# A change to a kernel

A Trainium2 kernel in raw Bass. Each change is traced through the code before it is run; then its result is given, and at the end why.

## The inputs

The reference program's inputs, by name, type and shape:

~~~text
x: float32 [1250, 1024]
src: int32 [40000]
dst: int32 [40000]
L0_gnn_W1: float32 [1024, 1024]
L0_gnn_b1: float32 [1024]
L0_gnn_gamma: float32 [1024]
L0_gnn_beta: float32 [1024]
L0_gnn_W2: float32 [1024, 1024]
L0_gnn_b2: float32 [1024]
L0_mix_Wq: float32 [1024, 1024]
L0_mix_Wk: float32 [1024, 1024]
L0_mix_Wv: float32 [1024, 1024]
L0_mix_proj: float32 [64, 256]
L0_mix_Wo: float32 [1024, 1024]
L0_mix_bo: float32 [1024]
L0_ffn_Wr: float32 [8, 1024]
L0_ffn_W1: float32 [8, 512, 1024]
L0_ffn_W2: float32 [8, 1024, 256]
~~~

## The kernel

This version passes the check below. Parts that the changes do not touch are left out, as marked.

~~~python
from contextlib import ExitStack
import numpy as np
import concourse.bass as bass
from concourse import mybir
F32 = mybir.dt.float32
F32R = mybir.dt.float32r
BF16 = mybir.dt.bfloat16
F16 = mybir.dt.float16
I16 = mybir.dt.int16
I32 = mybir.dt.int32
U32 = mybir.dt.uint32
ALU = mybir.AluOpType
ACT = mybir.ActivationFunctionType
AX = mybir.AxisListType
N, D = 1250, 1024
T = 125
NT = N // T
ROWS = (slice(0, 112), slice(112, T))
LAND = 16 * len(ROWS)
KD = D // 128
CW = 418
NP = 3 * CW
NE = 40000
CH = 125
NCH = NE // CH
GC = 4
NG = NCH // GC
SPAN = 24
KW = NT * SPAN
NPD = 1280
KEY_STEP = 2048
ROUND_OFF = 12582912.0
HEADS, DH, FEAT = 16, 64, 256
PAIRS = HEADS // 2
EXP, FF = 8, 256
BN_EPS, LN_EPS, ATT_EPS = 1e-5, 1e-5, 1e-8
COMBOS = ((0, 0), (0, 1), (1, 0))
def slab_steps():
    s = []
    for p in range(PAIRS):
        s += [("K", p), ("Q", p)]
    s += [("O", f) for f in range(KD)]
    s += [("H", 1, f) for f in range(KD)] + [("H", 2, f) for f in range(KD)]
    return s
SLABS = slab_steps()
SLAB = {k: n for n, k in enumerate(SLABS)}
ROWS_AT = SLAB[("H", 2, 0)]
CHUNKS = ((0, 4), (4, 7), (7, 9), (9, 10))
LAST = len(CHUNKS) - 1
# ... lines 50 to 62 left out
WITHIN = groups_within()
LN_TILES = ((0, 1), (1, 2), (2, 4), (4, 6), (6, 8), (8, 10))
PARTS = {0: (), 1: (5,), 4: (3, 4, 6, 7), 6: (2, 3, 5, 6)}
V_PARTS = {1: (7,), 2: (5, 7), 3: (2, 5, 7)}
NDX = 4
def steps():
    def with_split(key, then=[], copied=4):
        n = SLAB[key] + 1
        o = [("P", n)] if n < len(SLABS) else []
        inside, behind = WITHIN[key][:4], WITHIN[key][4:]
        o += [("EO", g) for g in inside] + [("E", g) for g in inside[:copied]] + then
        return o + [("E", g) for g in inside[copied:]] + [("EO", g) for g in behind] + [key]
# ... lines 75 to 80 left out
        part = dict(zip(g, V_PARTS[len(g)])) if g else {}
# ... lines 82 to 120 left out
    for layer in (1, 2):
# ... lines 122 to 127 left out
                o.append(("P", ROWS_AT + t - KD + 4))
            if layer == 2 and t == KD - 1:
                o += [("P", ROWS_AT + 4), ("P", ROWS_AT + 5)]
            o.append(("Z", layer, t))
            if layer == 2 and t == 0:
                o.append(("HT", KD - 1))
            if layer == 2 and t == 1:
                o.append(("P", ROWS_AT + 1))
        for f in range(KD if layer == 1 else 0):
            o += with_split(("H", layer, f))
            if f == 4:
                o.append(("ZP", 2, 0))
            if f:
                o.append(("HT", f - 1))
    o += [("P", ROWS_AT + 6), ("P", ROWS_AT + 7)]
    in_front = {6: [("RT", 0), ("RK", 0)], 7: [("PX", 0), ("RW", 0), ("RX", 0), ("SL", 0)],
                8: [("RT", 1), ("RK", 1), ("RW", 1), ("RX", 1)], NT - 1: [("NA", NT - 1)]}
    for i in range(NT):
        o += in_front.get(i, [])
        if i:
            o.append(("FT", i - 1))
        if i == 8:
            o += [("PX", 1), ("SL", 1)]
        o += [("N", i), ("LN2", i)]
        if i == NT - 1:
            o.append(("R", 2))
        o.append(("FL", i))
        if i in (5, 7):
            o.append(("R", (i - 5) // 2))
    o += [("RT", 2), ("RK", 2), ("RW", 2), ("FT", NT - 1), ("PX", 2), ("RX", 2), ("SL", 2),
          ("R", LAST), ("RK", LAST), ("RW", LAST), ("PX", LAST), ("RX", LAST), ("SL", LAST)]
    return o
ORDER = steps()
INNER = {("XT", i) for i in range(1, NT)} | {("AT", p, 1) for p in range(PAIRS - 1)}
INNER |= {("FT", i) for i in range(NT - 1)}
AMID = {(6, 3): ("RT", 0), (7, 3): ("PX", 0), (8, 1): ("RT", 1), (8, 6): ("PX", 1)}
PSUM_KINDS = {"DG", "DT", "Z", "H", "HT", "XT", "V", "K", "Q", "KK", "QP", "AT",
              "O", "OT", "N", "FT", "R", "RT", "PX"}
ACT_KINDS = PSUM_KINDS - {"OT", "PX", "DG", "DT", "Q", "N"} | {"P", "ZP", "KC", "S", "RH", "LNB", "MP", "RP", "QE", "WV", "VL"}
DVE_KINDS = {"ZP", "Z", "P", "XT", "WV", "VL", "K", "QE", "KK", "S", "QP", "RC", "RH", "OT", "N", "DN", "DT",
             "FL", "FT", "RK", "RX", "SL", "MP", "RP"}
def numbered(kinds, order=ORDER):
    return {k: n + 1 for n, k in enumerate(k for k in order if k[0] in kinds)}
FULL = numbered(PSUM_KINDS)
ACTED = numbered(ACT_KINDS)
DVED = numbered(DVE_KINDS)
def places_of():
    place, before, last, turn = {}, {}, {}, 0
# ... lines 176 to 185 left out
        elif k[0] in ("R", "RT"):
# ... lines 187 to 192 left out
        before[k] = last.get(place[k])
        last[place[k]] = k
    return place, before
SLOT, BEFORE = places_of()
RT_ = 105
NRT = 4
CAP = NRT * RT_
ROUNDS = -(-N // CAP)
LIST = ROUNDS * CAP
HALVES = FF // 128
WS = 2 * HALVES
NFL = 2
NWS = EXP * WS
# ... lines 206 to 220 left out
ROUND = round_steps()
WIDE = numbered({"XE", "OUT"}, ROUND)
NARROW = numbered({"GA", "VA"}, ROUND)
R_FULL = numbered({"XE", "OUT", "GA", "VA"}, ROUND)
R_ACT = numbered({"WP", "W2P", "XE", "GA", "VA", "OUT"}, ROUND)
R_DVE = numbered({"WP", "W2P", "XE", "VA"}, ROUND)
WIDE_KEYS, NARROW_KEYS = list(WIDE), list(NARROW)
def build(nc, x, src_cols, dst_cols, dst_groups, slabs, wv, w1, w2, wr, proj, feat_rows, consts, turns, tie,
          iota, keys, eye, pe, blank, before, list_blank, tokens, expert_at, b2_rows, out):
    ctx = ExitStack()
    with ctx:
        sem = lambda name: ctx.enter_context(nc.semaphore(name))
        small = lambda name, shape, dt=F32: ctx.enter_context(nc.sbuf_tensor(name, shape, dt))
        ident = small("ident", [128, 128])
        onesf = small("onesf", [128, 128])
        ones_r = small("ones_r", [128, 128], F32R)
# ... lines 237 to 253 left out
        def at(name, off, shape, dt=F32):
            return nc.alloc_sbuf_tensor_at(name, shape, dt, offset=base + off)
        BIG = 2 * KD * NP * 4
# ... lines 257 to 260 left out
        R = BIG + 24576
# ... lines 262 to 279 left out
        oh_key = [at(f"oh_key{s}", R + 40480 + 1920 * s, [T, GC, KW], BF16) for s in range(2)]
        lane = at("lane", R + 92640, [T, T], F16)
        key_iota = at("key_iota", R + 101248, [T, KW], I16)
        oh_src = [at(f"oh_src{s}", R + 88032 + 1024 * s, [T, GC, 128], BF16) for s in range(2)]
        src_lo = at("src_lo", R + 90080, [CH, NCH])
        key_rel = at("key_rel", R + 91360, [CH, NCH])
        stage = [at(f"stage{s}", (R + 93056, R + 94016, R + 44320)[s], [T, KW]) for s in range(3)]
        raw = [at(f"raw{s}", R + (50176, 80896)[s], [T, CW, NT]) for s in range(2)]
        mixt = at("mixt", R + 75776, [128, NP])
        turn_no = at("turn_no", R + 45280, [128, NG])
        xw = [at(f"xw{n}", R + 66912 + 320 * n, [128, NG]) for n in range(4)]
        xs1 = [at(f"xs1_{n}", R + 69152 + 32 * n, [128, 1]) for n in range(6)]
        upto = bases[:, NG:2 * NG]
        xi = base_i[0:1, NG:NG + 3]
        x_src = at("x_src", R + 69440, [T, GC])
        x_key = at("x_key", R + 69472, [T, GC])
        adj = at("adj", R, [T, NT, NP], F32R)
        XS = R + 50176
        xs_raw = [at(f"xs_raw{s}", XS + 5120 * s, [T, NT, 128]) for s in range(2)]
        xs_p = [[at(f"xs_{'hl'[q]}{s}", XS + 10240 + 10240 * s + 5120 * q, [T, NT, 128], F32R)
                 for q in range(2)] for s in range(2)]
        ZT = XS + 30720
        ztmp = [at(f"ztmp{s}", ZT + 5024 * s, [128, NP]) for s in range(2)]
        htmp = [at(f"htmp{s}", ZT + 5024 * s, [128, NP]) for s in range(2)]
# ... lines 304 to 306 left out
        mixn = [at(f"mixn{s}", (R + 70656, R + 85920)[s], [T, NT, 128]) for s in range(2)]
# ... lines 308 to 345 left out
        counts = at("counts", R + 97056, [T, len(CHUNKS) * EXP], F16)
# ... lines 347 to 367 left out
        slot = [ctx.enter_context(nc.psum_tensor(f"slot{s}", [128, 1536], F32)) for s in range(2)]
        kvb = ctx.enter_context(nc.psum_tensor("kvb", [128, 512], F32))
        lsb = ctx.enter_context(nc.psum_tensor("lsb", [128, 512], F32))
        wide = [ps_[:, 0:1024] for ps_ in slot]
        sums = slot + [lsb, kvb]
        group_sum = [lsb[:T, 0:KW], kvb[:T, 0:KW]]
        narrow = [slot[0][:, 1024:1024 + CAP], slot[1][:, 1024:1024 + CAP], kvb[:, :CAP]]
        xn_d = nc.dram_tensor("xn_d", [N, D], F32, kind="Internal").ap()
        v_d = nc.dram_tensor("v_d", [N, D], F32, kind="Internal").ap()
        h_d = nc.dram_tensor("h_d", [KD, T, NT * 128], F32, kind="Internal").ap()
        adj_d = nc.dram_tensor("adj_d", [T, NPD, NT], F32, kind="Internal").ap()
        mix_d = nc.dram_tensor("mix_d", [N, D], F32, kind="Internal").ap()
        at_d = nc.dram_tensor("at_d", [KD, 2, 128, NP], F32, kind="Internal").ap()
        list_d = nc.dram_tensor("list_d", [EXP * LIST, 2], F32, kind="Internal").ap()
        flat_d = nc.dram_tensor("flat_d", [N + CAP, D], F32, kind="Internal").ap()
# ... lines 383 to 439 left out
        mix_stored = [sem(f"mix_stored{s}") for s in range(2)]
# ... lines 441 to 473 left out
        psum_full = sem("psum_full")
        slot_free = [sem(f"slot_free{s}") for s in range(2)]
        act_done = sem("act_done")
        dve_done = sem("dve_done")
# ... lines 478 to 481 left out
        def chunks(ap):
            return ap.rearrange("p (q c) -> p q c", c=CW)
        def cols(ps, rows_=128):
            return ps[:rows_, :].rearrange("p (q c) -> p q c", c=512)[:, :, :CW]
        def blocks(ps, n, w, rows_):
            return ps[:rows_, :n * 128].rearrange("p (j c) -> p j c", c=128)[:, :, :w]
        def qp(q, p, h):
            return (qp_end if p == PAIRS - 1 and h == 1 else qp_p)[q]
        def v_cols(v):
            return v.rearrange("p j (h c) -> p j h c", c=64)[:, :, 0:3:2, :]
        def kk_bank(k):
            return slot[SLOT[k]][:T, 512 * (k[2] % 3):512 * (k[2] % 3) + 2 * FEAT]
        def tiles_in(n):
            return len(range(n, NT, NDX))
        block = ctx.enter_context(nc.Block())
        @block.sync
        def _(sp):
            def spread(to, from_, sem_):
                for part in ROWS:
                    sp.dma_start(to[part], from_[part]).then_inc(sem_, 16)
            def load_x(i):
                spread(dx[i % NDX][:, :], x[T * i:T * i + T, :], x_landed[i])
            def load_wv(kt):
                sp.dma_start(wv_raw[kt][:, :], wv[kt]).then_inc(wv_landed[kt], 16)
            def load_v(p):
                heads = v_d.rearrange("(j p) (f c) -> f p j c", p=T, c=DH)
                for h in range(2):
                    spread(v_raw[:, :, 128 * h:128 * h + DH], heads[2 * p + h], v_landed)
            load_x(0)
            sp.dma_start(ident[:, :], consts).then_inc(ident_in, 16)
            for kt in range(4):
                load_wv(kt)
# ... lines 514 to 527 left out
            for h in range(2):
                sp.dma_start(proj_raw[own[h], :], proj
                             ).then_inc(proj_landed, 16)
            def load_xs(layer, t):
                s = t % 2
                if layer == 1:
                    spread(xs_raw[s][:, :, :], xn_d.rearrange("(j p) (f c) -> f p j c", p=T, c=128)[t],
                           xs_landed[s])
                else:
                    sp.wait_ge(h_stored, LAND * (t + 1))
                    spread(xs_raw[s][:, :, :].rearrange("p j c -> p (j c)"), h_d[t], xs_landed[s])
            def load_raw(h):
                spread(raw[h % 2][:, :, :].rearrange("p d j -> p (d j)"),
                       adj_d[:, CW * h:CW * h + CW, :].rearrange("p d j -> p (d j)"), raw_landed[h % 2])
            def load_pe(t):
                spread(pes[:, :, :].rearrange("p j c -> p (j c)"), pe[t], pe_landed)
            def load_xm(i):
                spread(xm[i % 2][:, :], mix_d[T * i:T * i + T, :], xm_landed[i % 2])
                spread(x_t[i % 2][:, :], x[T * i:T * i + T, :], xm_landed[i % 2])
            def load_att(t):
                for q in range(2):
                    sp.dma_start(big[q][:, t, :].bitcast(F32), at_d[t, q]).then_inc(at_landed[t], 16)
            def load_ws(m):
                sp.dma_start(ws_raw[m % 4][:, :], w1[m]).then_inc(ws_landed[m % 4], 16)
            def load_w2(e):
                sp.dma_start(w2_raw[:, :, :].rearrange("p a c -> p (a c)"), w2[e]).then_inc(w2_landed, 16)
            for k in ORDER:
                if k[0] == "LNB":
                    i = k[1]
                    sp.wait_ge(act_done, ACTED[k])
                    spread(xn_d[T * i:T * i + T, :], dx[i % NDX][:, :], xn_stored[i % NDX])
                elif k[0] == "XT":
# ... lines 560 to 564 left out
                elif k[0] == "V":
                    i = k[1]
                    sp.wait_ge(act_done, ACTED[k])
                    spread(v_d[T * i:T * i + T, :], vs[i % 2][:, :], v_stored[i % 2])
                    if i == NT - 1:
# ... lines 570 to 584 left out
                elif k == ("RP", 0):
                    sp.wait_ge(act_done, ACTED[k])
                    sp.wait_ge(dve_done, DVED[k])
                    load_raw(2)
                elif k == ("RP", 2):
                    sp.wait_ge(act_done, ACTED[k])
                    sp.wait_ge(dve_done, DVED[k])
                    for n in range(NDX):
# ... lines 593 to 609 left out
                elif k[0] == "HT":
                    sp.wait_ge(act_done, ACTED[k])
                    spread(h_d[k[1]],
                           hout[:, :], h_stored)
# ... lines 614 to 623 left out
                    sp.wait_ge(dve_done, DVED[k])
                    if p < PAIRS - 1:
                        for q in range(2):
                            sp.dma_start(at_d[p, q], att_p[q][:, :].bitcast(F32)).then_inc(att_stored, 16)
                    if p == PAIRS - 2:
                        for t in range(3, p):
                            load_att(t)
                        sp.wait_ge(att_stored, 32 * (PAIRS - 1))
                        load_att(p)
                elif k[0] == "OT":
                    f = k[1]
                    sp.wait_ge(dve_done, DVED[k])
                    spread(mix_d.rearrange("(j p) (f c) -> f p j c", p=T, c=128)[f], mixn[f // (KD - 1)][:, :, :],
                           mix_stored[f // (KD - 1)])
                elif k == ("N", 0):
                    sp.wait_ge(psum_full, FULL[("Z", 2, KD - 1)])
                    sp.wait_ge(dve_done, DVED[("Z", 2, KD - 1)])
                    sp.wait_ge(mix_stored[0], LAND * (KD - 1))
                    sp.wait_ge(mix_stored[1], LAND)
                    load_xm(0)
                    spread(b2b[:, :], b2_rows, b2_landed)
                    load_xm(1)
                    sp.dma_start(tie_t[:, :], tie).then_inc(const_in, 16)
# ... lines 647 to 684 left out
        def _(pool):
            pool.memset(onesf[:, :], 1.0).then_inc(memset_done, 1)
            pool.memset(ones_r[:, :].bitcast(F32), 1.0).then_inc(memset_done, 1)
            pool.memset(eps[:, :], LN_EPS).then_inc(memset_done, 1)
            pool.memset(wr_p[0][:, :].bitcast(F32), 0.0)
# ... lines 690 to 714 left out
            with pool.Fori(0, items) as r:
                pool.wait_ge(x_copied, r + 2)
                pool.sem_inc(x_listed, 1)
                first = pool.value_load(xi[:, 1:2], min_val=0, max_val=NPD - SPAN)
                pool.dma_start(adj_d[:, bass.ds(first, SPAN), :].rearrange("p d j -> p (d j)"), stage[0][:, :],
                               accum_op=ALU.add).then_inc(x_added, 16)
                pool.wait_ge(x_added, r * 16 + 16)
                pool.sem_inc(x_ended, 1)
            pool.sem_inc(adj_complete, 1)
            pool.wait_ge(list_cleared, 16)
            for c, (a, b) in enumerate(CHUNKS):
                pool.wait_ge(spots_ready, c + 1)
                for j in range(a, b):
                    for w in range(2):
                        pool.indirect_dma_start(list_d, bass.IndirectOffsetOnAxis(ap=spots[:, 2 * j + w:2 * j + w + 1], axis=0),
                                                rec[:, j, w, :], None).then_inc(listed, 16)
            pool.wait_ge(listed, 32 * NT)
            pool.sem_inc(lists_free, 1)
            pool.wait_ge(blanks_in, 32)
# ... lines 734 to 740 left out
                def gather(e):
                    pool.wait_ge(list_landed[e], r * 16 + 16)
                    if e >= 2:
                        pool.wait_ge(expert_full, r * len(R_FULL) + R_FULL[("XE", e - 2, NRT - 1)])
                    pool.sem_inc(pool_passed, 1)
                    for i in range(NRT):
                        pool.indirect_dma_start(xg[e % 2][:, i, :], None, flat_d,
                                                bass.IndirectOffsetOnAxis(ap=lists[:, e, i, 0:1].bitcast(U32), axis=0)
                                                ).then_inc(gathered[e % 2][i], 16)
# ... lines 750 to 764 left out
        def _(act):
            links = [0]
            def link(ins):
                links[0] += 1
                ins.then_inc(achain, 1)
                act.wait_ge(achain, links[0])
            def done(k, ins, free=True):
                ins.then_inc(act_done, 1)
            copy = lambda o, i, **kw: act.activation(o, i, ACT.Copy, **kw)
            for k in ORDER:
# ... lines 775 to 793 left out
                elif kind == "LNB":
                    i = k[1]
                    act.wait_ge(rstd_ready, 1 + [a <= i < b for a, b in LN_TILES].index(True))
                    x_ = dx[i % NDX][:, :]
                    act.activation(x_, x_, ACT.Identity, bias=nmean[:, i:i + 1],
# ... lines 799 to 830 left out
                elif kind == "O":
                    f = k[1]
                    act.wait_ge(*((psum_full, FULL[("OT", f - 1)]) if f else (rows_in, 16)))
                    act.activation(chunks(mixt[:, :]), cols(ps), ACT.Identity, bias=boc[:, f:f + 1]
                                   ).then_inc(act_done, 1)
                elif kind == "ZP":
                    _, layer, t = k
                    act.wait_ge(xs_scaled, (layer - 1) * KD + t + 1)
                    if t >= 2:
                        act.wait_ge(psum_full, FULL[("Z", layer, t - 2)])
                    if layer == 1 and t == 1:
                        act.wait_ge(mix_stored[0], LAND * (KD - 1))
                    copy(xs_p[t % 2][0][:, :, :], xs_raw[t % 2][:, :, :]).then_inc(act_done, 1)
                elif kind == "Z":
                    _, layer, t = k
                    act.wait_ge(z_scaled, (layer - 1) * KD + t + 1)
                    copy(big[0][:, t, :], ztmp[t % 2][:, :]).then_inc(act_done, 1)
                elif kind == "P":
# ... lines 849 to 853 left out
                    if part >= 2:
                        act.wait_ge(psum_full, FULL[("Z", 2, KD - 2 if part < 4 else KD - 1)]) if part > 2 else None
                        copy(rows_p[part][0], slab_raw[n % 2][:, :]).then_inc(act_done, 1)
                        continue
# ... lines 858 to 960 left out
                def full(k):
                    act.wait_ge(expert_full, r * len(R_FULL) + R_FULL[k])
# ... lines 963 to 1005 left out
        def _(dve):
            links = [0]
            def link(ins):
                links[0] += 1
                ins.then_inc(chain, 1)
                dve.wait_ge(chain, links[0])
            def tt(o, a, b, op):
                return dve.tensor_tensor(o, a, b, op)
            def ts(o, a, s1, op0, s2=None, op1=None):
                return dve.tensor_scalar(o, a, s1, s2, op0, op1) if op1 is not None else \
                    dve.tensor_scalar(o, a, s1, None, op0)
            def newton(res, v, root, n, rows_, tmp):
                a, b = tmp[:rows_, 0:n], tmp[:rows_, n:2 * n]
                link(dve.reciprocal(a, root))
                link(tt(b, a, a, ALU.mult))
                link(tt(b, b, v, ALU.mult))
                link(ts(b, b, -0.5, ALU.mult, 1.5, ALU.add))
                return tt(res, a, b, ALU.mult)
            def find_bases():
                dve.wait_ge(edges_in, 16)
                link(dve.tensor_copy(grp_f[:, :], grp_i[:, :]))
                dve.tensor_reduce(gmm[:, 0:1], grp_f[:, :], AX.X, ALU.min)
                link(dve.tensor_reduce(gmm[:, 1:2], grp_f[:, :], AX.X, ALU.max))
                dve.wait_ge(ident_in, 16)
                ts(mins[:, 0:NG], ident[:NG, :NG], gmm[:, 0:1], ALU.mult)
                ts(mins[:, NG:2 * NG], ident[:NG, :NG], gmm[:, 1:2], ALU.mult).then_inc(mins_ready, 1)
            def find_keys():
                dve.wait_ge(bases_full, 1)
# ... lines 1034 to 1071 left out
                    def x_link(ins):
                        x_links[0] += 1
                        ins.then_inc(x_chain, 1)
                        dve.wait_ge(x_chain, r * 15 + x_links[0])
# ... lines 1076 to 1099 left out
            for k in ORDER:
# ... lines 1101 to 1143 left out
                    dve.wait_ge(psum_full, FULL[("V", NT - 1)])
                    count_items()
                elif kind == "XD":
                    dve.wait_ge(e_full, NG)
                    extra_items()
                elif kind == "RP":
                    h = k[1]
                    dve.wait_ge(raw_landed[h % 2], LAND * (h // 2 + 1))
                    o = CW * h
                    dve.tensor_copy(adj[:, NT // 2:, o:o + CW], raw[h % 2][:, :, NT // 2:].rearrange("p d j -> p j d")
                                    ).then_inc(dve_done, 1)
                elif kind == "DG":
                    dve.wait_ge(psum_full, u)
                    ts(chunks(ztmp[0][:, :]), cols(ps), 1.0, ALU.max).then_inc(deg_ready, 1)
                elif kind == "DN":
                    dve.wait_ge(deg_sqrt, 1)
                    dve.wait_ge(deg_ready, 1)
                    link(dve.reciprocal(ztmp[1][:, :], dinv_b[:, :]))
                    link(tt(dinv_b[:, :], ztmp[1][:, :], ztmp[1][:, :], ALU.mult))
                    link(tt(dinv_b[:, :], dinv_b[:, :], ztmp[0][:, :], ALU.mult))
# ... lines 1164 to 1173 left out
                elif kind == "ZP":
# ... lines 1175 to 1182 left out
                    tt(raw_, raw_, dinv[:, :].unsqueeze(2).to_broadcast([T, NT, 128]), ALU.mult
                       ).then_inc(xs_scaled, 1)
                    dve.wait_ge(act_done, ACTED[k])
                    tt(xs_p[s_][1][:, :, :], raw_, xs_p[s_][0][:, :, :].bitcast(F32), ALU.subtract
                       ).then_inc(dve_done, 1)
                elif kind == "Z":
# ... lines 1189 to 1191 left out
                    if layer == 1 and t == 1:
                        dve.wait_ge(mix_stored[1], LAND)
                    tt(chunks(ztmp[t % 2][:, :]), cols(ps), chunks(dinv_b[:, :]), ALU.mult).then_inc(z_scaled, 1)
                    dve.wait_ge(act_done, ACTED[k])
                    tt(big[1][:, t, :], ztmp[t % 2][:, :], big[0][:, t, :].bitcast(F32), ALU.subtract
                       ).then_inc(dve_done, 1)
                elif kind == "P":
                    n = k[1]
                    dve.wait_ge(act_done, ACTED[k])
                    if n >= ROWS_AT + 2:
                        hi, lo = rows_p[n - ROWS_AT]
# ... lines 1203 to 1224 left out
                elif kind in ("XT", "FT"):
                    i = k[1]
                    dve.wait_ge(act_done, ACTED[k])
                    tt(big[1][:, :, T * i:T * i + T], blocks(ps, KD, T, 128),
                       big[0][:, :, T * i:T * i + T].bitcast(F32), ALU.subtract).then_inc(dve_done, 1)
                elif kind == "WV":
                    hi, lo = wv_p[k[1]]
                    dve.wait_ge(act_done, ACTED[k])
                    tt(lo, wv_raw[k[1]][:, :], hi.bitcast(F32), ALU.subtract).then_inc(dve_done, 1)
                elif kind == "VL":
                    dve.wait_ge(act_done, ACTED[k])
                    tt(v_cols(v_p[1][:, :, :]), v_cols(v_raw[:, :, :]),
                       v_cols(v_p[0][:, :, :].bitcast(F32)), ALU.subtract).then_inc(dve_done, 1)
                elif kind in ("K", "QE"):
                    parts = k_s if kind == "K" else q_s
                    ps = sums[SLOT[(kind[0], k[1])]]
                    for h in (0, 1) if kind == "K" else k[2:]:
                        dve.wait_ge(*((half_made, k[1] + 1) if kind == "K" and h == 0 else (act_done, ACTED[k])))
                        ins = tt(chunks(parts[h][own[1 - h], :]), cols(ps)[own[h]],
                                 chunks(parts[h][own[h], :].bitcast(F32)), ALU.subtract)
                    ins.then_inc(dve_done, 1)
                elif kind == "KK":
                    dve.wait_ge(act_done, ACTED[k])
                    dve.scalar_tensor_tensor(
                        out=kk_p[k[2] % 3][1][:, :], in0=kk_bank(k), scalar=0.0,
                        in1=kk_p[k[2] % 3][0][:, :].bitcast(F32), op0=ALU.max, op1=ALU.subtract
                    ).then_inc(dve_done, 1)
                elif kind == "S":
                    dve.wait_ge(act_done, ACTED[k])
                    tt(s_p[1][:, :, :, :].rearrange("p h f c -> p (h f c)"), lsb[:, :],
                       s_p[0][:, :, :, :].bitcast(F32).rearrange("p h f c -> p (h f c)"), ALU.subtract
                       ).then_inc(dve_done, 1)
                elif kind == "MP":
                    dve.wait_ge(act_done, ACTED[k])
                    for h in range(2):
                        ts(proj_l[h][own[1 - h], :], proj_raw[own[1 - h], :], 0.0, ALU.mult)
                        ins = tt(proj_l[h][own[h], :], proj_raw[own[h], :], proj_h[own[h], :].bitcast(F32), ALU.subtract)
                    ins.then_inc(dve_done, 1)
                elif kind == "QP":
                    dve.wait_ge(act_done, ACTED[k])
                    dve.scalar_tensor_tensor(
                        out=chunks(qp(1, k[1], k[2])[:, k[3], :]), in0=cols(ps), scalar=0.0,
# ... lines 1267 to 1274 left out
                elif kind == "RC":
# ... lines 1276 to 1278 left out
                    link(dve.reciprocal(nrm[:, :], nrm[:, :]))
                    dve.wait_ge(act_done, ACTED[("AT", p, 1)])
                    tt(num[:, :], num[:, :], nrm[:, :], ALU.mult).then_inc(dve_done, 1)
                elif kind == "RH":
                    p = k[1]
                    dve.wait_ge(act_done, ACTED[k])
                    if 0 < p < PAIRS - 1:
                        dve.wait_ge(att_stored, 32 * p)
# ... lines 1287 to 1416 left out
                def acted(k):
                    dve.wait_ge(expert_act, r * len(R_ACT) + R_ACT[k])
# ... lines 1419 to 1451 left out
        def _(ten):
            def free_slot(k):
                before = BEFORE[k]
                if before:
                    if before[0] == "H" and before[1] == 1:
                        ten.wait_ge(h_biased, before[2] + 1)
                    elif before[0] == "DG":
                        ten.wait_ge(deg_ready, 1)
                    elif before[0] == "Q":
                        ten.wait_ge(dve_done, DVED[("QE", before[1], 1)])
                    elif before[0] == "AT" and before[2] == 0:
                        ten.wait_ge(act_done, ACTED[before])
                        ten.wait_ge(nrm_low, before[1] + 1)
                    elif before[0] == "PX":
                        ten.wait_ge(dve_done, DVED[("SL", before[1])])
                    elif before[0] in LAST_READER_DVE:
                        if before[0] == "Z":
                            ten.wait_ge(z_scaled, (before[1] - 1) * KD + before[2] + 1)
                        else:
                            ten.wait_ge(dve_done, DVED[before])
                    else:
                        ten.wait_ge(act_done, ACTED[before])
            def group_product(g):
                ten.wait_ge(e_made, g + 1)
                if g >= 2:
                    ten.wait_ge(e_copied, g - 1)
                for j in range(GC):
                    mm = ten.matmul(group_sum[g % 2], oh_src[g % 2][:, j, 0:T],
                                    oh_key[g % 2][:, j, :], start=(j == 0), stop=(j == GC - 1), skip_group_check=True)
                mm.then_inc(e_full, 1)
            def router_product(k):
# ... lines 1483 to 1485 left out
                first = T * a - (T * (b - a)) % 2
                ten.wait_ge(dve_done, DVED[("FT", b - 1)])
                if k[1] == LAST:
                    for kt in range(KD):
# ... lines 1490 to 1501 left out
            def logit_transposes(k):
                a, b = CHUNKS[k[1]]
                ten.wait_ge(act_done, ACTED[("R", k[1])])
                free_slot(k)
                for j in range(b - a):
                    mm = ten.transpose(kvb[:T, 2 * EXP * j:2 * EXP * j + 2 * EXP], lgt[:, T * j:T * j + T],
                                       ident[:2 * EXP, :2 * EXP])
                mm.then_inc(psum_full, 1)
# ... lines 1510 to 1527 left out
                if c == LAST:
                    for j in range(a, b):
                        mm = ten.matmul(kvb[:T, 384:384 + EXP], before_t[:, T:], sel[:, EXP * j:EXP * j + EXP],
                                        start=False, stop=(j == b - 1), skip_group_check=True)
                for j in range(a, b - 1):
                    mm = ten.matmul(to[:, EXP * (j + 1 - a):].rearrange("p (j e) -> p j e", e=EXP), before_t[:, T:],
                                    sel[:, EXP * j:EXP * j + EXP].unsqueeze(1).to_broadcast([T, b - 1 - j, EXP]),
                                    start=False, stop=(j == b - 2), skip_group_check=True)
                mm.then_inc(psum_full, 1)
            def mix_transposes(f):
                free_slot(("OT", f))
                ps = sums[SLOT[("OT", f)]]
                ten.wait_ge(act_done, ACTED[("O", f)])
                for j in range(NT):
                    mm = ten.transpose(ps[:T, 128 * j:128 * j + 128], mixt[:, T * j:T * j + T], ident[:, :])
                mm.then_inc(psum_full, 1)
            def token_transposes(k):
                i = k[1]
                free_slot(k)
                ps = sums[SLOT[k]]
                if k[0] == "XT":
                    src_t = dx[i % NDX]
                    ten.wait_ge(ident_in, 16)
                    ten.wait_ge(act_done, ACTED[("LNB", i)])
                else:
                    src_t = flat[i % NFL]
# ... lines 1554 to 1557 left out
            def attention_product(k):
                p, h = k[1], k[2]
                free_slot(k)
                ps = sums[SLOT[k]]
                ten.wait_ge(dve_done, DVED[("S", p)])
                ten.wait_ge(dve_done, DVED[("QP", p, h, 1)])
                for f in range(2):
                    for c, (a, b) in enumerate(COMBOS):
                        for q in range(3):
                            mm = ten.matmul(ps[:, 512 * q:512 * q + CW], s_p[a][:, h, f, :],
                                            qp(b, p, h)[:, f, CW * q:CW * q + CW],
                                            start=(f == 0 and c == 0), stop=(f == 1 and c == 2))
                mm.then_inc(psum_full, 1)
# ... lines 1571 to 1592 left out
            def slab_product(k, ps):
                n = SLAB[k]
                inside = WITHIN[k]
                ten.wait_ge(dve_done, DVED[("P", n)])
                w = slab_p[n % 2]
                for kt in range(KD):
                    if k == ("O", 0) and kt < KD - 1:
                        ten.wait_ge(at_landed[kt], 32)
                    if k == ("O", 0) and kt == KD - 1:
                        ten.wait_ge(dve_done, DVED[("RH", PAIRS - 1)])
                    if k == ("H", 1, 0) and kt == KD - 1:
                        ten.wait_ge(dve_done, DVED[("Z", 1, KD - 1)])
                    for c, (a, b) in enumerate(COMBOS):
                        for q in range(3):
                            mm = ten.matmul(ps[:, 512 * q:512 * q + CW], w[a][:, kt, :],
                                            big[b][:, kt, CW * q:CW * q + CW],
                                            start=(kt == 0 and c == 0), stop=(kt == KD - 1 and c == 2))
                    if kt == 2 and k[0] == "O" and k[1]:
                        mix_transposes(k[1] - 1)
                    if kt == 1 and k[0] == "Q" and k[1]:
                        attention_product(("AT", k[1] - 1, 1))
                    if kt == KD - 1:
                        mm.then_inc(psum_full, 1)
                    for i, g in enumerate(inside[:4]):
                        if PARTS[len(inside)][i] == kt:
                            if k[1] and i == 0:
                                ten.wait_ge(dve_done, DVED[("S", k[1] - 1)])
                            group_product(g)
            for k in ORDER:
# ... lines 1622 to 1651 left out
                if kind == "OT" or kind not in PSUM_KINDS and kind not in ("KV", "S"):
                    continue
                if kind in PSUM_KINDS:
                    ps = sums[SLOT[k]]
                    free_slot(k)
                if kind == "DG":
                    for h in range(3):
                        ten.wait_ge(act_done, ACTED[("RP", h)])
                        ten.wait_ge(dve_done, DVED[("RP", h)])
                    for j in range(NT):
                        for q in range(3):
                            mm = ten.matmul(ps[:, 512 * q:512 * q + CW], ones_r[:T, :], adj[:, j, CW * q:CW * q + CW],
                                            start=(j == 0), stop=(j == NT - 1))
                elif kind == "DT":
                    ten.wait_ge(deg_ready, 1)
                    for j in range(NT):
                        mm = ten.transpose(ps[:T, 16 * j:16 * j + 16], ztmp[0][0:16, T * j:T * j + T],
                                           ident[:16, :16])
                elif kind == "Z":
                    _, layer, t = k
                    ten.wait_ge(dve_done, DVED[("ZP", layer, t)])
                    for j in range(NT):
                        if layer == 1 and t == 0 and j == 2:
# ... lines 1675 to 1682 left out
                    continue
                elif kind in ("H", "K", "Q", "O"):
                    if kind == "H" and k[2] == 0:
                        ten.wait_ge(dve_done, DVED[("Z", 1, KD - 2)])
                    if kind == "Q" and k[1] == 0:
                        ten.wait_ge(dve_done, DVED[("MP",)])
                    slab_product(k, ps)
                    continue
                elif kind == "HT":
                    src_t = htmp[k[1] % 2]
                    ten.wait_ge(act_done, ACTED[("H", 1, k[1])])
                    for j in range(NT):
                        mm = ten.transpose(ps[:T, 128 * j:128 * j + 128], src_t[:, T * j:T * j + T], ident[:, :])
                elif kind == "KK":
                    p, i = k[1], k[2]
                    if i == 0:
                        ten.wait_ge(dve_done, DVED[("K", p)])
                    for h in range(2):
                        for c, part in enumerate((proj_h, proj_l[h])):
                            mm = ten.matmul(kk_bank(k)[:, FEAT * h:FEAT * h + FEAT], k_s[h][:, T * i:T * i + T], part[:, :],
                                            start=(h == 0 and c == 0), stop=(c == 1), skip_group_check=True)
                elif kind == "KV":
                    p, i = k[1], k[2]
                    ten.wait_ge(dve_done, DVED[("KK", p, i)])
                    if i == 0:
# ... lines 1708 to 1710 left out
                        if p:
                            ten.wait_ge(act_done, ACTED[("KC", p - 1)])
                    for h in range(2):
                        for c, (a, b) in enumerate(COMBOS):
# ... lines 1715 to 1721 left out
                elif kind == "S":
                    ten.wait_ge(act_done, ACTED[("KC", k[1])])
                    if k[1]:
                        ten.wait_ge(dve_done, DVED[("S", k[1] - 1)])
# ... lines 1726 to 1778 left out
                def dved(k):
                    ten.wait_ge(expert_dve, r * len(R_DVE) + R_DVE[k])
                def acted(k):
                    ten.wait_ge(expert_act, r * len(R_ACT) + R_ACT[k])
                def wide_free(k):
                    n = WIDE[k] - 1
                    if n >= 2:
                        before_ = WIDE_KEYS[n - 2]
                        (dved if before_[0] == "XE" else acted)(before_)
                def out_half(e, i, f):
                    to = wide[(WIDE[("OUT", e, i)] - 1) % 2]
                    for c, (a, b) in enumerate(COMBOS):
                        for q in range(2):
                            mm = ten.matmul(to[:RT_, 512 * q:512 * q + 512], a_p[a][:, f, RT_ * i:RT_ * i + RT_],
                                            w2_p[e % 2][b][:, f, 512 * q:512 * q + 512],
                                            start=(f == 0 and c == 0), stop=(f == 1 and c == 2))
                    return mm
# ... lines 1796 to 1841 left out
LAST_READER_DVE = {"DT", "Z", "XT", "FT", "K", "Q", "KK", "QP", "OT", "N", "PX"}
def encoding():
    pos = np.arange(N, dtype=np.float32)[:, None]
    div = np.exp(np.arange(0, D, 2, dtype=np.float32) * np.float32(-np.log(10000.0) / D)).astype(np.float32)
    ang = (pos * div).astype(np.float32)
    return np.stack([np.sin(ang), np.cos(ang)], axis=-1).reshape(N, D).astype(np.float32)
def kernel(x, src, dst, L0_gnn_W1, L0_gnn_b1, L0_gnn_gamma, L0_gnn_beta, L0_gnn_W2, L0_gnn_b2,
# ... lines 1849 to 1852 left out
    def columns(w):
        return np.asarray(w).reshape(KD, 128, KD, 128).transpose(2, 1, 0, 3).reshape(KD, 128, D)
# ... lines 1855 to 1859 left out
    def slab(key):
        if key[:2] == ("H", 2):
            return np.asarray(L0_gnn_W2)[128 * key[2]:128 * key[2] + 128]
        return by_name[key[:2] if key[0] == "H" else key[0]][key[-1]]
    f = np.asarray
    as_cols = lambda v: f(v).reshape(KD, 128).T
    arrays = {
# ... lines 1867 to 1877 left out
        "turns": np.tile(np.arange(NG, dtype=np.float32)[None], (128, 1)),
        "keys": np.tile((np.arange(NT)[None] * KEY_STEP + np.arange(SPAN)[:, None]).reshape(1, -1), (T, 1)
# ... lines 1880 to 1882 left out
        "tie": np.tile(np.tril(np.ones((EXP, EXP), np.float32), -1).reshape(1, -1), (T, 1)),
        "iota": np.tile(np.arange(N, dtype=np.float16)[None], (T, 1)),
        "pe": encoding().reshape(NT, T, KD, 128).transpose(2, 1, 0, 3).reshape(KD, T, NT * 128),
        "w1": w1,
        "b2_rows": np.tile(f(L0_gnn_b2).reshape(1, D), (T, 1)),
        "blank": np.zeros((CAP, D), np.float32),
        "before": np.concatenate([np.triu(np.ones((T, T)), 1), np.ones((T, T))], axis=1).astype(np.float16),
        "list_blank": np.stack([np.tile((N + np.arange(CAP)).astype(np.int32).view(np.float32)[None],
                                        (EXP * ROUNDS, 1)), np.zeros((EXP * ROUNDS, CAP), np.float32)], axis=2
                               ).reshape(EXP * ROUNDS, 2 * CAP),
        "tokens": np.stack([np.tile(np.arange(N, dtype=np.int32).reshape(NT, T).T[:, :, None], (1, 1, 2)
                                    ).view(np.float32), np.zeros((T, NT, 2), np.float32)], axis=3
                           ).reshape(T, NT * 4),
        "expert_at": np.tile(np.arange(EXP, dtype=np.float32)[None] * LIST, (T, 1)),
# ... lines 1897 to 1899 left out
    args = {k: nc.dram_tensor(k + "_dram", v.shape, mybir.dt.from_np(v.dtype), kind="ExternalInput").ap()
            for k, v in arrays.items()}
    out = nc.dram_tensor("out_dram", (N + CAP, D), F32, kind="ExternalOutput").ap()
# ... lines 1903 to 1906 left out
~~~

## The check

Each version is built for the chip and then run in the instruction-level simulator with its race detector on. The run must end, and the outputs must be finite and agree with the reference within bounds. A version can fail by a data race, a semaphore race, a deadlock, NaN or inf, wrong values, a read of memory that it has not written, or a refusal by the build. The simulator fills memory that was never written with NaN and refuses most reads of bytes that still belong to an earlier tile. The race detector takes semaphore waits and drains, with what follows from them, as order. Queue order serves between TensorE's matmuls and transposes, except in the row-tile case below; on another engine it does not order a compute instruction's write after an earlier compute instruction's read, whatever the distance. It also counts as data races, when nothing orders them, two engines on one PSUM bank and 32-partition quadrant, reads included; two matmuls from different row tiles of one tiling mode into one bank and quadrant; and two Pool instructions in which different Q7 cores both read or both write the same 16 partitions, the cores being counted from each operand's start partition. A wait on an engine's compute instruction covers its earlier compute instructions. Most reads of SBUF or PSUM bytes last written under another tensor's name are refused, padding included.

## Change 1, to the kernel above

~~~diff
--- before.py
+++ after.py
@@ -134,11 +134,9 @@
             if layer == 2 and t == 1:
                 o.append(("P", ROWS_AT + 1))
         for f in range(KD if layer == 1 else 0):
-            o += with_split(("H", layer, f))
+            o += with_split(("H", layer, f), [("HT", f - 1)] if f else [])
             if f == 4:
                 o.append(("ZP", 2, 0))
-            if f:
-                o.append(("HT", f - 1))
     o += [("P", ROWS_AT + 6), ("P", ROWS_AT + 7)]
     in_front = {6: [("RT", 0), ("RK", 0)], 7: [("PX", 0), ("RW", 0), ("RX", 0), ("SL", 0)],
                 8: [("RT", 1), ("RK", 1), ("RW", 1), ("RX", 1)], NT - 1: [("NA", NT - 1)]}
@@ -159,7 +157,7 @@
     return o
 ORDER = steps()
 INNER = {("XT", i) for i in range(1, NT)} | {("AT", p, 1) for p in range(PAIRS - 1)}
-INNER |= {("FT", i) for i in range(NT - 1)}
+INNER |= {("FT", i) for i in range(NT - 1)} | {("HT", f) for f in range(KD - 1)}
 AMID = {(6, 3): ("RT", 0), (7, 3): ("PX", 0), (8, 1): ("RT", 1), (8, 6): ("PX", 1)}
 PSUM_KINDS = {"DG", "DT", "Z", "H", "HT", "XT", "V", "K", "Q", "KK", "QP", "AT",
               "O", "OT", "N", "FT", "R", "RT", "PX"}
@@ -286,6 +284,7 @@
         stage = [at(f"stage{s}", (R + 93056, R + 94016, R + 44320)[s], [T, KW]) for s in range(3)]
         raw = [at(f"raw{s}", R + (50176, 80896)[s], [T, CW, NT]) for s in range(2)]
         mixt = at("mixt", R + 75776, [128, NP])
+        deg_part = [at(f"deg_part{h}", R + (66896, 68568, 97616)[h], [T, CW], F32R) for h in range(3)]
         turn_no = at("turn_no", R + 45280, [128, NG])
         xw = [at(f"xw{n}", R + 66912 + 320 * n, [128, NG]) for n in range(4)]
         xs1 = [at(f"xs1_{n}", R + 69152 + 32 * n, [128, 1]) for n in range(6)]
@@ -630,11 +629,6 @@
                             load_att(t)
                         sp.wait_ge(att_stored, 32 * (PAIRS - 1))
                         load_att(p)
-                elif k[0] == "OT":
-                    f = k[1]
-                    sp.wait_ge(dve_done, DVED[k])
-                    spread(mix_d.rearrange("(j p) (f c) -> f p j c", p=T, c=128)[f], mixn[f // (KD - 1)][:, :, :],
-                           mix_stored[f // (KD - 1)])
                 elif k == ("N", 0):
                     sp.wait_ge(psum_full, FULL[("Z", 2, KD - 1)])
                     sp.wait_ge(dve_done, DVED[("Z", 2, KD - 1)])
@@ -721,6 +715,11 @@
                 pool.wait_ge(x_added, r * 16 + 16)
                 pool.sem_inc(x_ended, 1)
             pool.sem_inc(adj_complete, 1)
+            for f in range(KD):
+                pool.wait_ge(dve_done, DVED[("OT", f)])
+                for part in ROWS:
+                    pool.dma_start(mix_d.rearrange("(j p) (f c) -> f p j c", p=T, c=128)[f][part],
+                                   mixn[f // (KD - 1)][part]).then_inc(mix_stored[f // (KD - 1)], 16)
             pool.wait_ge(list_cleared, 16)
             for c, (a, b) in enumerate(CHUNKS):
                 pool.wait_ge(spots_ready, c + 1)
@@ -1150,8 +1149,8 @@
                     h = k[1]
                     dve.wait_ge(raw_landed[h % 2], LAND * (h // 2 + 1))
                     o = CW * h
-                    dve.tensor_copy(adj[:, NT // 2:, o:o + CW], raw[h % 2][:, :, NT // 2:].rearrange("p d j -> p j d")
-                                    ).then_inc(dve_done, 1)
+                    dve.tensor_copy(adj[:, NT // 2:, o:o + CW], raw[h % 2][:, :, NT // 2:].rearrange("p d j -> p j d"))
+                    dve.tensor_reduce(deg_part[h][:, :], raw[h % 2][:, :, :], AX.X, ALU.add).then_inc(dve_done, 1)
                 elif kind == "DG":
                     dve.wait_ge(psum_full, u)
                     ts(chunks(ztmp[0][:, :]), cols(ps), 1.0, ALU.max).then_inc(deg_ready, 1)
@@ -1534,6 +1533,11 @@
                                     sel[:, EXP * j:EXP * j + EXP].unsqueeze(1).to_broadcast([T, b - 1 - j, EXP]),
                                     start=False, stop=(j == b - 2), skip_group_check=True)
                 mm.then_inc(psum_full, 1)
+            def hidden_transposes(f, ps):
+                ten.wait_ge(act_done, ACTED[("H", 1, f)])
+                for j in range(NT):
+                    mm = ten.transpose(ps[:T, 128 * j:128 * j + 128], htmp[f % 2][:, T * j:T * j + T], ident[:, :])
+                mm.then_inc(psum_full, 1)
             def mix_transposes(f):
                 free_slot(("OT", f))
                 ps = sums[SLOT[("OT", f)]]
@@ -1609,6 +1613,9 @@
                                             start=(kt == 0 and c == 0), stop=(kt == KD - 1 and c == 2))
                     if kt == 2 and k[0] == "O" and k[1]:
                         mix_transposes(k[1] - 1)
+                    if kt == 4 and k[0] == "H" and k[2]:
+                        free_slot(("HT", k[2] - 1))
+                        hidden_transposes(k[2] - 1, sums[SLOT[("HT", k[2] - 1)]])
                     if kt == 1 and k[0] == "Q" and k[1]:
                         attention_product(("AT", k[1] - 1, 1))
                     if kt == KD - 1:
@@ -1658,10 +1665,9 @@
                     for h in range(3):
                         ten.wait_ge(act_done, ACTED[("RP", h)])
                         ten.wait_ge(dve_done, DVED[("RP", h)])
-                    for j in range(NT):
-                        for q in range(3):
-                            mm = ten.matmul(ps[:, 512 * q:512 * q + CW], ones_r[:T, :], adj[:, j, CW * q:CW * q + CW],
-                                            start=(j == 0), stop=(j == NT - 1))
+                    for q in range(3):
+                        mm = ten.matmul(ps[:, 512 * q:512 * q + CW], ones_r[:T, :], deg_part[q][:, :],
+                                        start=True, stop=True)
                 elif kind == "DT":
                     ten.wait_ge(deg_ready, 1)
                     for j in range(NT):
@@ -1689,10 +1695,8 @@
                     slab_product(k, ps)
                     continue
                 elif kind == "HT":
-                    src_t = htmp[k[1] % 2]
-                    ten.wait_ge(act_done, ACTED[("H", 1, k[1])])
-                    for j in range(NT):
-                        mm = ten.transpose(ps[:T, 128 * j:128 * j + 128], src_t[:, T * j:T * j + T], ident[:, :])
+                    hidden_transposes(k[1], ps)
+                    continue
                 elif kind == "KK":
                     p, i = k[1], k[2]
                     if i == 0:
~~~

### Trace

1. Hunks in order.
 - `steps`: for layer 1, `("HT", f-1)` goes in front of `("H",1,f)` instead of behind it.
 - `INNER` gains HT 0..6.
 - Three F32R buffers `deg_part` of [125, 418] at R+66896, R+68568 and R+97616.
 - SP: the OT branch is removed (waits on `dve_done`, stores of `mixn`, increments of `mix_stored`).
 - Pool: the same stores, behind `adj_complete`.
 - DVE RP: adds a `tensor_reduce` of `raw`; the `dve_done` increment moves to it.
 - TensorE: `hidden_transposes`, called at kt 4 of an H slab; DG becomes three matmuls over `deg_part`; the HT branch calls the helper and continues.

2. Counting of `psum_full` for HT. ORDER now reads H0, P, HT0, H1, P, HT1, H2, and so on to HT6, H7, then Z(2,0), HT7. In `slab_product`, `if kt == 4 and k[0] == "H" and k[2]` issues HT f-1, whose last transpose increments. H f increments at kt 7. At f = 1, 4 and 7 the increments come as HT0/H1, HT3/H4, HT6/H7, as numbered. For f = 0, `k[2]` is 0 and nothing is issued. HT7 is not in `INNER`, goes through the HT branch, and the added `continue` prevents a second increment. The skip through `INNER` in the TensorE loop is left out (1622 to 1651). The counts agree.

3. Could the transposes share PSUM banks with the open H accumulation? `places_of` is partly left out. The printed `turn` suggests alternation, under which HT f-1 and H f are neighbours and take different slots. BEFORE of HT f-1 is H f-1 (`h_biased` ≥ f), and BEFORE of H f, for f ≥ 2, is HT f-2 (`act_done`). Around the end, HT6 and Z(2,0) share one slot, H7 and HT7 the other; `free_slot` has a wait for each. No bank conflict appears in the printed lines.

4. Can the embedded transposes cause a cycle? Inside H f, at kt 4, TensorE waits for `h_biased` ≥ f, which ACT gives while handling H f-1. At kt 4, TensorE waits for `ACTED[("H",1,f-1)]`. For f = 1, ACT handles H0 before P and HT0, so this wait is met without H1. ACT then reaches HT0, fed from kt 4, and then H1, fed at kt 7. The middle trip f = 4 has HT3, H4, then ZP(2,0); DVE's ZP depends on the first stored h tile, which comes from HT0. The last trip waits for ACT at H6 only. For `htmp`: HT f-1 reads `htmp[(f-1)%2]` and ACT's H f writes the other one; ACT's H f+1 comes behind ACT's HT f-1, which has seen `psum_full` for those reads. No cycle and no overwrite.

5. Bytes of `deg_part`. 418*4 = 1672. Buffer 0 is R+66896..68568, buffer 1 is 68568..70240, buffer 2 is 97616..99288. `raw[0]` is 418*10*4 = 16720 bytes, 50176..66896; `raw[1]` ends at 80896+16720 = 97616. `mixn[0]` starts at 70656 and `adj` ends at 50160. All edges touch without overlap. `xw` (66912..68192), `xs1` and `x_src` do overlap buffers 0 and 1. They serve `extra_items`, which is partly left out; the adjacency that `load_raw` fetches is complete only after `adj_complete`, behind Pool's `x_copied` waits, so `raw_landed` puts DVE behind those readers. What else lives near 97616 is in omitted lines; `counts` ends at 97120 and `key_iota` begins at 101248.

6. Who overwrites `deg_part` afterwards? `xs_p[0][1]` covers R+65536..70656. DVE writes it in ZP(1,0), after scaling by `dinv`, which comes through DG and DT; DVE has waited for `psum_full` of DG by then. That wait covers the three matmul reads.

7. The RP reduction. `raw[h%2]` is [T, CW, NT] and AX.X sums NT, leaving [T, CW]; the input and output are SBUF. `spread` loads all 4180 elements per row, and `raw_landed` is awaited for h = 0, 1, 2. Could `load_raw(2)` overwrite `raw[0]` too early? SP waits for `dve_done` of RP 0, which now sits on the reduction and, by the check's rule, covers the copy before it. DG's write of `ztmp[0]` over `raw[1]` comes after `psum_full` of DG, whose matmuls waited for RP 1. The output type is F32R, four bytes wide like `adj`, which the passing DVE copy writes; the Trainium skill gives DVE arithmetic as fp32 and does not say that such an output is refused. A builder objection is a small remaining risk.

8. DG values. Old: the sum over j and partitions of `adj[p, j, col]`. New: first the sum over j in `raw[p, col, j]`, then ones over 125 partitions. Block q uses `deg_part[q]`, filled by h = q with `o = CW*h`. The edge counts are small integers, so the sums are exact. Each of the three banks gets one matmul with start and stop. The DG waits on ACT's and DVE's RP remain, so Z's later reads of `adj` are still ordered.

9. Mix stores on Pool. The DMA source is `mixn[...][part]`, rows 0..112 and 112..125, shape [rows, 10, 128], matching `mix_d[f][part]`. Same dtype and no transpose, so a DMA from the GpSimd queue is legal. Each f adds 32 to its semaphore: index 0 reaches 7*32 at f = 6, index 1 reaches 32 at f = 7. The consumers' constants, `LAND * (KD - 1)` and `LAND`, match. In the DMA page of the Trainium skill, two DMAs in flight on one semaphore can fill each other's count, so a partial count does not show that one of them has landed; every printed wait is a multiple of 32.

10. Can Pool deadlock? The stores stand behind `adj_complete`, hence behind all extra items. DVE's reuse of `mixn[0]` for OT 1 needs OT 0 stored. If XD stood behind OT 1 in DVE order, Pool and DVE would wait on each other. The place of XD is in omitted lines of `steps`. The layout gives evidence: `raw[0]` and `raw[1]` avoid `mixt` and `mixn[0]`, so the RP loads were laid out to run beside the O phase, with the adjacency ended by then. In `slab_product` a wait on `S` of pair k[1]-1 stands before `group_product`, which fits groups inside K and Q slabs, ending before O. A cycle is not shown, but is not excluded by a printed line.

11. Does Pool hold up anything later? `list_cleared` and `spots_ready` belong to the router phase, after Z layer 2. OT 7 needs TensorE, ACT and DVE. Nothing printed needs Pool between `adj_complete` and the lists.

12. Does removing SP's OT wait expose a load? `load_raw(2)` has its own RP waits, and `("N",0)` waits for both `mix_stored` values before `load_xm`. ACT's ZP(1,1) and DVE's Z(1,1) hold writes over `mixn[0]` and `mixn[1]` until they are stored. The place of `load_raw(0)` and `load_raw(1)` is left out.

13. Weighing. No printed line yields a fault. The riskiest new dependence is Pool's stores behind `adj_complete`; among accesses, it is `deg_part` over `xw`, closed by `raw_landed` behind `adj_complete`. The residual risks are a hang from XD's place, a hidden buffer at R+97616, and the F32R reduction. The forecast is that the version passes.

Verdict before the run: it passes the check (chance of passing: 75 in 100).

### Result

The version was refused by the build.

~~~text
AssertionError: SBUF tensor deg_part0_110 offset=193680 not aligned to 32
  line 1907, in kernel: build(nc, **args, out=out)
  line 287, in build: deg_part = [at(f"deg_part{h}", R + (66896, 68568, 97616)[h], [T, CW], F32R) for h in range(3)]
  line 253, in at: return nc.alloc_sbuf_tensor_at(name, shape, dt, offset=base + off)
~~~

## Trying a fix

The message says `deg_part0` starts at byte 193680 of its partition, which is not a multiple of 32. `at` passes `base + off`, and 193680 - 66896 puts `base + R` at 126784, which is 32 * 3962. So each offset after `R` must itself be a multiple of 32. The added line gives 66896, 68568 and 97616, with remainders 16, 24 and 16: all three starts are wrong, and the build stopped at the first. The two outer ones are the exact ends of `raw[0]` and `raw[1]`. A repair needs three aligned starts, 1672 bytes apart at least, clear of `raw` and `mixn[0]`. Rounding up in place gives 66912, 68608 and 97632, which keeps the intended gaps; moving into `raw` would need new waits.

~~~diff
--- before.py
+++ after.py
@@ -285,5 +285,5 @@
         raw = [at(f"raw{s}", R + (50176, 80896)[s], [T, CW, NT]) for s in range(2)]
         mixt = at("mixt", R + 75776, [128, NP])
-        deg_part = [at(f"deg_part{h}", R + (66896, 68568, 97616)[h], [T, CW], F32R) for h in range(3)]
+        deg_part = [at(f"deg_part{h}", R + (66912, 68608, 97632)[h], [T, CW], F32R) for h in range(3)]
         turn_no = at("turn_no", R + 45280, [128, NG])
         xw = [at(f"xw{n}", R + 66912 + 320 * n, [128, NG]) for n in range(4)]
~~~

The buffers now end at 68584, 70280 and 99304, or 68608, 70304 and 99328 when padded to 32. The first two stay below `mixn[0]` at 70656 and the third below `key_iota` at 101248, and all three starts are multiples of 32, so the refusal should go. The new risk in the bytes is a left-out buffer behind 97632. The refusal also hid the F32R reduction and the place of XD before Pool's stores. These remain open, but a pass is more likely than not. Chance of passing: 70 in 100.

The patched version was refused by the build.

~~~text
ValueError: Not accumulating in float32! This might be a precision bug. Fix or silence `with nc.allow_low_precision(reason=...):`
  line 1907, in kernel: build(nc, **args, out=out)
  line 1004, in build: @block.vector
  line 1153, in _: dve.tensor_reduce(deg_part[h][:, :], raw[h % 2][:, :, :], AX.X, ALU.add).then_inc(dve_done, 1)
~~~

### A second try, on top of the first

The run shows that the first fault is gone: the three starts are accepted. Another fault that it hid now shows, at the reduction added in DVE's RP. The build refuses a `tensor_reduce` sum whose output is not float32, unless it is silenced as the message puts it, and the change declares `deg_part` as `F32R`. The old `tensor_copy` into the F32R tensor `adj` only moved values, so no such rule applied; `tensor_reduce` with `ALU.add` accumulates. A repair can sum into a float32 tensor and give DG's matmul two operands of one type. The message also offers silencing it. Declaring `deg_part` as `F32` and taking `onesf` in place of `ones_r` supplies both. Pool fills `onesf` in front of `ones_r`, so whatever ordered DG behind the second memset covers the first.

~~~diff
--- before.py
+++ after.py
@@ -285,5 +285,5 @@
         raw = [at(f"raw{s}", R + (50176, 80896)[s], [T, CW, NT]) for s in range(2)]
         mixt = at("mixt", R + 75776, [128, NP])
-        deg_part = [at(f"deg_part{h}", R + (66912, 68608, 97632)[h], [T, CW], F32R) for h in range(3)]
+        deg_part = [at(f"deg_part{h}", R + (66912, 68608, 97632)[h], [T, CW]) for h in range(3)]
         turn_no = at("turn_no", R + 45280, [128, NG])
         xw = [at(f"xw{n}", R + 66912 + 320 * n, [128, NG]) for n in range(4)]
@@ -1667,5 +1667,5 @@
                         ten.wait_ge(dve_done, DVED[("RP", h)])
                     for q in range(3):
-                        mm = ten.matmul(ps[:, 512 * q:512 * q + CW], ones_r[:T, :], deg_part[q][:, :],
+                        mm = ten.matmul(ps[:, 512 * q:512 * q + CW], onesf[:T, :], deg_part[q][:, :],
                                         start=True, stop=True)
                 elif kind == "DT":
~~~

Source and output of the sum are now float32, so the refusal should go. Sizes, offsets and semaphore counts stay as they were, and each bank still gets one matmul of 418 columns with start and stop. The product of ones and small counts is exact. The remaining risks are a left-out buffer behind 97632, a hang from XD's place, and a left-out wait that leaned on SP's former stores. A pass is still the likelier end. Chance of passing: 73 in 100.

The patched version passed the check.

The run confirms that the moved starts and the float32 sums pass together; no run tested the float32 sums with `ones_r`, so the need for `onesf` is not shown, and the patched version was not run on a chip. It cures both refusals and gives up `F32R` operands in DG. Summing in float32 and copying to `F32R` is another possible repair, which was not run. That a wait orders DG behind the memsets rests on left-out lines. "keeps the intended gaps" is false: the starts had touched; the patch adds gaps. Nor is 68608 a rounding up in place: 68568 rounds up to 68576, which lies inside the first buffer, and 68608 is the next multiple of 32 past that buffer's end at 68584.

## Why change 1 failed

Two rules decide the case, and both come from the build's messages. A tensor that `alloc_sbuf_tensor_at` places, as `at` calls it here, has to start at a multiple of 32. A `tensor_reduce` that adds has to have a float32 output unless the kernel silences the check with `nc.allow_low_precision`, and `F32R` does not count as float32 although its elements are as wide.

Before the change no printed line broke either rule. The printed literal offsets given to `at` were aligned, and RP only copied into `adj`.

On a chip. The build refuses this version, so no program exists and nothing reaches a chip.

The trace in hindsight. Step 5 went wrong. It says "All edges touch without overlap". Not all of them touch, since buffer 1 ended 416 bytes before `mixn[0]`. More to the point, only overlap was tested, and any byte offset was assumed to be acceptable. The printed code hinted at the rule: `ztmp` holds 5016 bytes but is spaced by 5024 = 157 * 32, and `xs1` spaces four-byte columns by 32.

Step 7 did see the second risk, the reduction into F32R, but called it "a small remaining risk". It leaned on the `tensor_copy` into `adj`, which accumulates nothing and so says little about an accumulation check. The run after the first try was refused at this reduction.

Step 11's "Nothing printed needs Pool between `adj_complete` and the lists" is also false, though it did not decide the result: the change puts the stores that increment `mix_stored` there, and ACT's ZP(1,1), DVE's Z(1,1) and SP's `("N", 0)` wait for them.

Step 13's "No printed line yields a fault" is false, because the printed line that places `deg_part` does. The step ranked a hang and a hidden buffer without naming alignment at all. Neither is borne out: the patched version passes with Pool's stores behind `adj_complete` and with the third buffer 16 bytes further on.

To carry over. When a change places SBUF tensors by literal offsets, take base plus offset modulo 32 for each one as well as testing for overlap, above all where buffers are packed edge to edge. When it adds a summing reduction whose output is not float32, as with F32R here, check for the builder's low-precision guard separately: a copy into F32R that passes says nothing about a sum.
